# A change to a kernel

A Trainium2 kernel in raw Bass. Each change is traced through the code before it is run; then its result is given, and at the end why.

## The inputs

From the reference program:

~~~python
kernel_name = 'mk_gps_d4_gnn_r8_b511d7'
~~~

The reference program's inputs, by name, type and shape:

~~~text
x: float32 [512, 768]
src: int32 [8704]
dst: int32 [8704]
edge_attr_256: float32 [8704, 256]
edge_type_3: int32 [8704]
edge_type_4: int32 [8704]
L0_gnn_Wn: float32 [768, 768]
L0_gnn_bn: float32 [768]
L0_gnn_We: float32 [768, 256]
L0_gnn_be: float32 [768]
L0_gnn_W1: float32 [3, 768, 1536]
L0_gnn_b1: float32 [3, 768]
L0_gnn_ln_g: float32 [3, 768]
L0_gnn_ln_b: float32 [3, 768]
L0_gnn_W2: float32 [3, 768, 768]
L0_gnn_b2: float32 [3, 768]
L0_gnn_Wqkv: float32 [2304, 768]
L0_gnn_bqkv: float32 [2304]
L0_gnn_Wo: float32 [768, 768]
L0_gnn_bo: float32 [768]
L0_mix_qkv_w: float32 [2304, 768]
L0_mix_qkv_b: float32 [2304]
L0_mix_proj_w: float32 [768, 768]
L0_mix_proj_b: float32 [768]
L0_mix_rf: float32 [256, 96]
L0_ffn_Ws: float32 [768, 8]
L0_ffn_bs: float32 [8]
L0_ffn_W1: float32 [8, 768, 384]
L0_ffn_b1: float32 [8, 384]
L0_ffn_W2: float32 [8, 384, 768]
L0_ffn_b2: float32 [8, 768]
L1_gnn_W1: float32 [3, 768, 768]
L1_gnn_q1: float32 [768, 4]
L1_gnn_k1: float32 [768, 4]
L1_gnn_b1: float32 [768]
L1_gnn_W2: float32 [3, 768, 768]
L1_gnn_q2: float32 [768, 1]
L1_gnn_k2: float32 [768, 1]
L1_gnn_b2: float32 [768]
L1_mix_W_qkv: float32 [768, 2304]
L1_mix_W_proj: float32 [768, 768]
L1_mix_b_proj: float32 [768]
L1_mix_gamma: float32 [768]
L1_mix_beta: float32 [768]
L1_mix_random_features: float32 [256, 64]
L1_ffn_in_weight: float32 [384, 768]
L1_ffn_in_bias: float32 [384]
L1_ffn_out_weight: float32 [384, 768]
L2_gnn_W1: float32 [4, 768, 768]
L2_gnn_root1: float32 [768, 768]
L2_gnn_b1: float32 [768]
L2_gnn_W2: float32 [4, 768, 768]
L2_gnn_root2: float32 [768, 768]
L2_gnn_b2: float32 [768]
L2_gnn_W3: float32 [4, 768, 768]
L2_gnn_root3: float32 [768, 768]
L2_gnn_b3: float32 [768]
L2_mix_w_qkv: float32 [768, 2304]
L2_mix_w_proj: float32 [768, 768]
L2_mix_b_proj: float32 [768]
L2_ffn_Wg: float32 [768, 8]
L2_ffn_W1: float32 [8, 768, 384]
L2_ffn_b1: float32 [8, 384]
L2_ffn_W2: float32 [8, 384, 768]
L2_ffn_b2: float32 [8, 768]
L3_gnn_W_fc: float32 [64, 64]
L3_gnn_attn_l: float32 [12, 64]
L3_gnn_attn_r: float32 [12, 64]
L3_gnn_W_res: float32 [64, 64]
L3_mix_w_qkv: float32 [768, 2304]
L3_mix_w_proj: float32 [768, 768]
L3_mix_b_proj: float32 [768]
L3_ffn_gate_weight: float32 [16, 768]
L3_ffn_Wg: float32 [16, 3072, 768]
L3_ffn_Wu: float32 [16, 3072, 768]
L3_ffn_Wd: float32 [16, 768, 3072]
L3_ffn_Ws_g: float32 [1536, 768]
L3_ffn_Ws_u: float32 [1536, 768]
L3_ffn_Ws_d: float32 [768, 1536]
~~~

## The kernel

This version passes the check below. Parts that the changes do not touch are left out, as marked.

~~~python
import numpy as np
import concourse.bass as bass
from concourse import mybir
from contextlib import ExitStack, contextmanager
STOP = 8
N, D, P = 512, 768, 128
E, EC = 8704, 8704 // 128
KC, NT = D // P, N // P
H8, D8 = 8, 96
M_RF = 256
SLOT, RING = 1024, 6
NB = 4
ME, MF = 8, 384
NE, CAP, FX = 16, 64, 3072
NPAIR = NE // 2
FB, FC = FX // 512, FX // P
XSLOT, XRING = KC * 512, 6
SHARED = 1536
# ... lines 19 to 36 left out
    at, out = 0, {}
# ... lines 38 to 44 left out
        self.sem, self.known, self.found = sem, dict(known), known
        self.n, self.loop, self.final = 0, None, bool(known)
    def tick(self, label=None):
        self.n += 1
        if label is not None:
            self.found[label] = (self.n, self.loop[0] if self.loop else None)
        return 1
    def now(self, ahead=0):
        if not self.loop:
            return self.n + ahead
        name, it = self.loop
        return it * self.known.get(("step", name), 1) + (self.n + ahead)
    def at(self, label, back=0):
        n, name = self.known[label] if self.final else (1, None)
        if name is None:
            return n
        step, times = self.known[("step", name)], self.known[("times", name)]
        if Tally.around and Tally.around[0] == name:
            return Tally.around[1] * step + (n - back * step)
        return n + (times - 1) * step
def program(nc, io, tables):
# ... lines 66 to 68 left out
    with ctx:
        def sb(name, shape, dt=f32):
            return ctx.enter_context(nc.sbuf_tensor(name, list(shape), dt))
# ... lines 72 to 74 left out
        CNT, A_, B_, C_, D_, XN_, T_, QK_, PQ_, XT_, WR_, E_, F_, END = (
            0, 32, 44, 56, 68, 80, 92, 108, 116, 124, 136, 160, 172, 184)
        mem = sb("mem", [P, END * KB])
        def area(kb, a, b, c=None, rows=P):
            size = a * b * (c or 1)
            v = mem[0:rows, int(kb * KB):int(kb * KB) + size]
            if c is None:
                return v.rearrange("p (a b) -> p a b", a=a)
            return v.rearrange("p (a b c) -> p a b c", a=a, b=b)
# ... lines 84 to 90 left out
        XT, XN = chunks(XT_), chunks(XN_)
# ... lines 92 to 105 left out
        probs, probs_t = area(T_, NT, N), area(T_ + 8, NT, N)
        att96, h96 = heads96(C_), heads96(D_)
        pq0, pk0, kv0 = area(PQ_, 2, N), area(PQ_ + 4, NT, M_RF), area(E_, 2, 2 * D8)
        pq1, pk1, kv1 = area(PQ_, 2, 2, N), area(E_, NT, M_RF), area(F_, 2, 2, 2 * P)
        ktok = area(E_, NT, P)
        scores = area(T_, 3, NT, N)
        weights_t = [area(84, NT, N), area(CNT + 24, NT, N)]
        weights_t3 = area(D_, 3, NT, N)
        krow = area(PQ_, 3, N, rows=12)
        mask = [area(E_ + 8 * r, NT, N) for r in range(3)]
        hidden = chunks(A_, 24)
        scale_row = chunks(T_, ME)
        comb_t = area(PQ_, 1, N, rows=ME)[:, 0, :]
        shared_hidden = chunks(T_, SHARED // P)
        weights_g = [area(CNT + 8, NT, N), area(CNT + 16, NT, N)]
# ... lines 121 to 132 stand in the diff
        ident, ones = sb("ident", [P, P]), sb("ones", [P, P])
# ... lines 134 to 139 stand in the diff
        one_row, shift_row = sb("one_row", [1, P], bf16), sb("shift_row", [1, N], bf16)
        down8 = sb("down8", [P, ME])
        stat = sb("stat", [P, 256])
        logit, comb, gate_exp = sb("logit", [P, NT, ME]), sb("comb", [P, NT, ME]), sb("gate_exp", [P, NT, ME])
# ... lines 144 to 150 stand in the diff
        bank_full, bank_free, tile_free, x_tile_free, agg_done, act_done, dve_done, pool_done = (tally[n] for n in tally)
        w_in = [sem(f"w_in{i}") for i in range(RING)]
        x_tile_in = [sem(f"x_tile_in{i}") for i in range(XRING)]
        x_in, cols_in, small_in, edge_in = sem("x_in"), sem("cols_in"), sem("small_in"), sem("edge_in")
        feat_in = [sem(f"feat_in{i}") for i in range(4)]
        onehot_ready, onehot_used = sem("onehot_ready"), sem("onehot_used")
        spilled = [sem(f"spilled{r}") for r in range(REL4 + 1)]
        reloaded, out_done = [sem("reloaded4"), sem("reloaded1")], sem("out_done")
        def col(name, i, rows=P):
            at = cols_at[name] + i
            if isinstance(i, int):
                return cols[0:rows, at:at + 1]
            return cols[0:rows, bass.ds(at, 1)]
# ... lines 164 to 181 left out
        def _(sp):
            sp.dma_start(XT, io["xT"]).then_inc(x_in, 16)
# ... lines 184 to 186 left out
            with sp.Fori(0, io["weights"].shape[0] // RING - 1) as i:
                for s in range(RING):
                    sp.wait_ge(tile_free.sem, i * RING + (s + 1))
# ... lines 190 to 198 left out
            sp.dma_start(io["out"], XT).then_inc(out_done, 16)
            sp.wait_ge(out_done, 16)
        @block.gpsimd
        def _(pool):
            for n in range(4):
                pool.dma_start(edge_i[:, n, :], io["edges"][n]).then_inc(edge_in, 16)
            for name, shape in SMALL:
                pool.dma_start(small[name][tuple(slice(None) for _ in shape)], io[name]).then_inc(small_in, 16)
# ... lines 207 to 219 left out
            nc.gpsimd.memset(ones[:, :], 1.0).then_inc(pool_done.sem, pool_done.tick("zeros"))
            pool.wait_ge(pool_done.sem, pool_done.at("zeros"))
            nc.gpsimd.affine_select(out=ident[:, :], in_=ident[:, :], compare_op=ALU.not_equal, fill=1.0,
                                                   base=0, pattern=[[-1, P]], channel_multiplier=1).then_inc(pool_done.sem, pool_done.tick("ident"))
            pool.wait_ge(pool_done.sem, pool_done.at("ident"))
# ... lines 225 to 268 left out
        def _(pe):
            state = {"tile": 0, "x_tile": 0, "pending": None}
            def mm(out, lhsT, rhs, start=True, stop=True, last=False, transpose=False):
                if transpose:
                    ins = nc.tensor.transpose(out, lhsT, ident[0:lhsT.shape[0], 0:lhsT.shape[0]])
                else:
                    ins = nc.tensor.matmul(out, lhsT, rhs, start=start, stop=stop)
                if state["pending"] and not last:
                    ins.then_inc(state["pending"].sem, state["pending"].tick())
                    state["pending"] = None
                return ins
            def open_bank():
                if bank_full.loop or bank_full.n >= NB:
                    pe.wait_ge(bank_free.sem, bank_full.now(1 - NB))
                return bank[bank_full.n % NB]
            def group(out, pairs, last=True):
                pairs = list(pairs)
                for n, (lhsT, rhs) in enumerate(pairs):
                    end = n == len(pairs) - 1
                    ins = mm(out, lhsT, rhs, n == 0, end, last and end)
                return ins
            def take_tile():
                t = state["tile"]
                value = 16 * (t // RING + 1)
                if tile_free.loop:
                    name, it = tile_free.loop
                    value = it * (16 * (tile_free.known.get(("step", name), RING) // RING)) + value
                pe.wait_ge(w_in[t % RING], value)
                state["tile"] += 1
                return t % RING
# ... lines 299 to 303 left out
            def linear(label, n_out, tiles, moving, ready=None, width=P, extra=None):
                total = sum(n for n, _ in tiles) + (extra is not None)
                for m in range(n_out):
                    out = open_bank()[0:width, :]
                    k = 0
                    for n, rows in tiles:
                        slot = take_tile()
                        for j in range(n):
                            if m == 0 and ready:
                                ready(k)
                            k += 1
                            ins = mm(out, ring[0:rows, slot, j * width:(j + 1) * width], moving(k - 1),
                                     k == 1, k == total, k == total)
                        if k < total - (extra is not None):
                            state["pending"] = tile_free
                    if extra is not None:
                        ins = mm(out, ring[0:ME, slot, KC * P:KC * P + P], extra, False, True, True)
                    state["pending"] = tile_free
                    ins.then_inc(bank_full.sem, bank_full.tick((label, m)))
            def to_tokens(label, source, ready=None):
                blocks = [(t, m) for t in range(NT) for m in range(KC)]
                for n in range(KC):
                    out = open_bank()
                    for j, (t, m) in enumerate(blocks[4 * n:4 * n + 4]):
                        if ready and t == 0:
                            ready(m)
                        ins = mm(out[:, j * P:(j + 1) * P], source[:, m, t * P:(t + 1) * P], None, last=j == 3, transpose=True)
                    ins.then_inc(bank_full.sem, bank_full.tick((label, n)))
# ... lines 332 to 341 left out
            def after(what, label, back=0):
                return lambda k: pe.wait_ge(what.sem, what.at((label, k), back))
# ... lines 344 to 351 left out
            of = lambda source: (lambda k: source[:, k, :])
            WHOLE, BY96 = [(KC, P)], [(H8, D8)]
# ... lines 354 to 387 left out
                        pe.wait_ge(act_done.sem, act_done.at(("group", n - 2)))
# ... lines 389 to 396 left out
            pe.wait_ge(act_done.sem, act_done.at(("group", len(GROUPS) * len(PACKED) - 2)))
# ... lines 398 to 408 left out
            def softmax_attention():
# ... lines 410 to 412 left out
                for h in range(H8):
# ... lines 414 to 426 left out
                    for c in range(NT):
                        out = open_bank()
                        for t in range(NT):
                            ins = mm(out[:, t * P:(t + 1) * P], probs[:, t, c * P:(c + 1) * P], None,
                                     last=t == NT - 1, transpose=True)
# ... lines 432 to 504 left out
                    ins.then_inc(bank_full.sem, bank_full.tick((tag, "scale", e)))
# ... lines 506 to 570 left out
            def weights_transposed(tag, h, r, buf):
                pe.wait_ge(dve_done.sem, dve_done.at((tag, "diag", h)))
                for c in range(NT):
                    out = open_bank()
                    for t in range(NT):
                        ins = mm(out[:, t * P:(t + 1) * P], scores[:, buf, t, c * P:(c + 1) * P], diag[h % 2][:, t, :],
                                 last=t == NT - 1)
                    ins.then_inc(bank_full.sem, bank_full.tick((tag, "weights_t", h, r, c)))
            def rgat(which, source, tiles, ready, q, k):
                tag, heads, relations = which
                rows = [tokens(a) for a in (A_, B_, C_)]
# ... lines 582 to 612 left out
            def elu_attention():
# ... lines 614 to 616 left out
                for p in range(KC):
# ... lines 618 to 637 left out
                    for j in range(2):
                        out = open_bank()
                        mm(out[:, :], kv_diag[:, j, :], own[:, 0, :], last=True).then_inc(bank_full.sem, bank_full.tick(("e_out", p, j)))
                linear("proj2", KC, WHOLE, of(chunks(A_)), after(dve_done, "e_att"))
            def rgcn_layer(tag, ready):
                x_rows = tokens(T_)
# ... lines 644 to 656 left out
            if STOP >= 1:
                linear("nodes0", KC, WHOLE, x_n, after(dve_done, "ln0"))
                linear("edge_part", KC, [(2, P)], of(edge_sum_t), lambda k: pe.wait_ge(bank_free.sem, bank_free.at(("edge_sum_t", k))))
# ... lines 660 to 662 left out
                with loop(pe, "gnn0", 3, (bank_full, tile_free, agg_done)):
                    to_tokens("tok0", chunks(A_), lambda m: pe.wait_ge(dve_done.sem, dve_done.at(("nodes", m), 1)))
# ... lines 665 to 675 left out
            if STOP >= 3:
# ... lines 677 to 679 left out
                rgat(RGAT2, of(h96), BY96, lambda k: pe.wait_ge(dve_done.sem, dve_done.at((("rgat1", "elu"), k))), small["q2"], small["k2"])
# ... lines 681 to 694 left out
            def graph_attention():
                ft_t, ft_rows = chunks(B_), tokens(A_)
                for m in range(KC):
                    pe.wait_ge(dve_done.sem, dve_done.at(("ln6", m)))
                    out = open_bank()
                    mm(out[:, :], small["fc"][:, :], XN[:, m, :], last=True).then_inc(bank_full.sem, bank_full.tick(("ft", m)))
                to_tokens("ft_rows", ft_t, after(bank_free, "ft"))
                for m in range(KC):
                    out = open_bank()
                    mm(out[:, :], small["res"][:, :], XN[:, m, :], last=True).then_inc(bank_full.sem, bank_full.tick(("res", m)))
# ... lines 705 to 707 left out
                def aggregated(h):
                    out = open_bank()
                    m = h // 2
                    for c in range(NT):
                        pe.wait_ge(bank_free.sem, bank_free.at((tag, "weights_t", h, 0, c)))
                        ins = mm(out[:, :], ft_rows[:, c, m * P:(m + 1) * P], weights_g[h % 2][:, c, :],
# ... lines 714 to 721 left out
                    if h:
                        aggregated(h - 1)
                aggregated(heads - 1)
            def experts():
                out = open_bank()
                all_of(dve_done, "ln7")
                ins = group(out[0:NE, :], [(small["L3_gate"][:, k, :], XN[:, k, :]) for k in range(KC)])
                ins.then_inc(bank_full.sem, bank_full.tick("x_logit"))
                linear("shared_up", 2 * SHARED // P, WHOLE, x_n)
                linear("shared_down", KC, WHOLE * 2, of(shared_hidden), after(dve_done, "shared_hidden"))
                state["pending"] = None
                while state["tile"] % RING:
                    take_tile()
                to_tokens("x_rows", XN)
                for label, n in (("slots", 2), ("score", 1)):
                    out = open_bank()
                    pe.wait_ge(dve_done.sem, dve_done.at("x_slots"))
                    for t in range(NT):
# ... lines 740 to 752 stand in the diff
                                [(place[:, t, p * P:(p + 1) * P], score_of[:, t, :]) for t in range(NT)], p == NPAIR - 1)
                ins.then_inc(bank_full.sem, bank_full.tick("x_slot_score"))
                for p in range(NPAIR):
                    out = open_bank()
                    for t in range(NT):
                        ins = mm(out[:, t * P:(t + 1) * P], place[:, t, p * P:(p + 1) * P], None, last=t == NT - 1, transpose=True)
                    ins.then_inc(bank_full.sem, bank_full.tick(("x_place_t", p)))
                while bank_full.n % NB:
                    out = open_bank()
                    mm(out[:, 0:P], ones[:, :], ident[:, :], last=True).then_inc(bank_full.sem, bank_full.tick())
# ... lines 763 to 769 stand in the diff
                            out = open_bank()
                            slots = [take_x_tile(pair, tiles) for e in range(2)]
                            for k in range(KC):
                                for e, rows in enumerate(half_rows):
                                    ins = mm(out[rows, :], x_pair[:, k, rows], x_ring[:, slots[e], k * 512:(k + 1) * 512],
                                             k == 0, k == KC - 1, k == KC - 1)
                                    if k == KC - 1 and e == 0:
                                        ins.then_inc(x_tile_free.sem, x_tile_free.tick())
                            state["pending"] = x_tile_free
                            ins.then_inc(bank_full.sem, bank_full.tick((kind, b)))
                    for b in range(FB):
                        out = open_bank()
                        pe.wait_ge(dve_done.sem, dve_done.at(("x_h", b)))
                        for c in range(4):
                            ins = nc.tensor.transpose(out[:, c * P:(c + 1) * P], x_hidden[:, b, c * P:(c + 1) * P], ident[:, :])
                            if state["pending"]:
                                ins.then_inc(state["pending"].sem, state["pending"].tick())
                                state["pending"] = None
                        ins.then_inc(bank_full.sem, bank_full.tick(("x_h_t", b)))
                    for half in range(2):
                        out = open_bank()
                        for j in range(3):
                            slots = [take_x_tile(pair, tiles) for e in range(2)]
                            for k in range(8):
                                c = 8 * j + k
                                pe.wait_ge(bank_free.sem, bank_free.at(("x_h_t", c // 4)))
                                for e, rows in enumerate(half_rows):
                                    ins = mm(out[rows, 0:D // 2], x_hidden_t[:, c, rows],
                                             x_ring[:, slots[e], k * (D // 2):(k + 1) * (D // 2)], c == 0, c == FC - 1, k == 7)
                                    if k == 7 and e == 0:
# ... lines 800 to 811 stand in the diff
                linear("xq", KC, WHOLE, x_n)
                linear("xk", KC, WHOLE, x_n)
                linear("xv", KC, WHOLE, x_n)
                linear("proj3", KC, WHOLE, of(chunks(T_)), after(dve_done, "xy"))
            if STOP >= 8:
                norm_sums("ln7", XT, after(dve_done, "proj3_x"))
                experts()
        @block.scalar
        def _(act):
            ev_reader = [None, None]
            def filled():
                return bank[bank_free.n % NB]
            def linear(label, n_out, dst, func=ACT.Identity, bias=None, width=P, scale=1.0, before=None):
                for m in range(n_out):
                    act.wait_ge(bank_full.sem, bank_free.now(1))
                    src = filled()
                    if before:
                        before(m)
                    how = {} if bias is None else {"bias": bias(m)}
                    nc.scalar.activation(dst(m), src[0:width, :], func, scale=scale, **how).then_inc(bank_free.sem, bank_free.tick((label, m)))
            def residual(label, bias=None):
                for m in range(KC):
                    act.wait_ge(bank_full.sem, bank_free.now(1))
                    src = filled()
                    if ev_reader[m % 2]:
                        act.wait_ge(dve_done.sem, dve_done.at(ev_reader[m % 2]))
                    how = {} if bias is None else {"bias": bias(m)}
                    nc.scalar.activation(EV[:, m % 2, :], src[:, :], ACT.Identity, **how).then_inc(bank_free.sem, bank_free.tick((label, m)))
                    ev_reader[m % 2] = (label + "_x", m)
# ... lines 841 to 844 left out
            def to_tokens(label, dst):
                flat = dst.rearrange("p t f -> p (t f)")
                for n in range(KC):
                    act.wait_ge(bank_full.sem, bank_free.now(1))
                    nc.scalar.activation(flat[:, n * 4 * P:(n + 1) * 4 * P], filled()[:, :], ACT.Identity).then_inc(
                        bank_free.sem, bank_free.tick((label, n)))
            def norm(label, values):
# ... lines 852 to 855 left out
                nc.scalar.activation(rstd[:, :], bank[6][:, :], ACT.Sqrt, scale=1.0 / D, bias=eps_col[:, :]).then_inc(
                    act_done.sem, act_done.tick((label, "std")))
            def of(dst):
                return lambda m: dst[:, m, :]
# ... lines 860 to 868 left out
            for t in range(NT):
                nc.scalar.activation(edge_sum[:, t, :], bank[4 + t][:, 0:256], ACT.Identity).then_inc(act_done.sem, act_done.tick("edge_sum"))
# ... lines 871 to 873 left out
            def unweighted(p):
                high = (fresh[1], fresh[3], cnt[1])[p]
                nc.scalar.activation(high, high, ACT.Identity, scale=1.0 / PACK).then_inc(act_done.sem, act_done.tick(("unweighted", p)))
            for p in range(len(PACKED)):
                for g, (_, stop) in enumerate(GROUPS):
# ... lines 879 to 886 left out
                    for c in range(NT):
                        nc.scalar.activation(high[:, c, :], banks[c][:, :], ACT.Identity, scale=1.0 / PACK, bias=round_col[:, :]).then_inc(
                            act_done.sem, act_done.tick(("rounded", n)))
                        nc.scalar.activation(group_sum[:, c, :], banks[c][:, :], ACT.Identity, bias=shift_col[:, :]).then_inc(
                            act_done.sem, act_done.tick(("group", n)))
                    act.wait_ge(act_done.sem, act_done.at(("rounded", n)))
                    nc.scalar.activation(high, high, ACT.Identity, scale=float(PACK), bias=unround_col[:, :]).then_inc(
# ... lines 894 to 902 left out
            def softmax_attention():
# ... lines 904 to 910 left out
                for h in range(H8):
                    for t in range(NT):
                        act.wait_ge(bank_full.sem, bank_free.now(1))
                        src = filled()
# ... lines 915 to 924 left out
            def performer96():
# ... lines 926 to 938 left out
                for h in range(H8):
# ... lines 940 to 952 left out
                    src = filled()
# ... lines 954 to 967 left out
                    nc.scalar.activation(scale_row[:, e, :], filled()[:, :], ACT.Identity).then_inc(bank_free.sem, bank_free.tick((tag, "scale", e)))
                linear((tag, "up1"), ME * MF // P - KC, lambda m: hidden[:, KC + m, :], func, lambda m: col(bias, KC + m))
                residual(tag)
            def performer64():
# ... lines 972 to 981 left out
                for p in range(KC):
# ... lines 983 to 994 left out
                    for s in range(2):
                        half = slice(64 * s, 64 * s + 64)
# ... lines 997 to 1007 left out
            def edge_scores(tag, heads, h, r, buf):
                act.wait_ge(bank_full.sem, bank_free.now(1))
                src = filled()
# ... lines 1011 to 1017 left out
            def rgat(which, xr):
# ... lines 1019 to 1032 left out
                for h in range(heads):
                    for r in range(relations):
                        n = relations * h + r
                        for c in range(NT):
                            dst = weights_t[n % 2] if tag == "rgat1" else weights_t3[:, r]
                            act.wait_ge(bank_full.sem, bank_free.now(1))
                            src = filled()
# ... lines 1040 to 1057 left out
                if tag == "rgat2":
                    for m in range(KC):
                        act.wait_ge(bank_full.sem, bank_free.now(1))
                        src = filled()
                        ev_free(m % 2, ("rgat2_x", m))
                        nc.scalar.activation(EV[:, m % 2, :], src[:, :], ACT.Identity, bias=col("L1_gnn_b2", m)).then_inc(bank_free.sem, bank_free.tick((tag, "out", m)))
            def elu_attention():
# ... lines 1065 to 1073 left out
                for p in range(KC):
# ... lines 1075 to 1079 left out
                    src = filled()
                    for s in range(2):
                        half = slice(64 * s, 64 * s + 64)
# ... lines 1083 to 1090 left out
                    src = filled()
# ... lines 1092 to 1103 left out
            if STOP >= 1:
# ... lines 1105 to 1108 left out
                with loop(act, "gnn0", 3, (bank_free, act_done)) as layer:
# ... lines 1110 to 1113 left out
                    for m in range(KC):
                        act.wait_ge(dve_done.sem, dve_done.at(("lnh", m)))
                        nc.scalar.activation(chunks(B_)[:, m, :], chunks(B_)[:, m, :], ACT.Relu, bias=col("L0_gnn_ln_b", layer * KC + m), scale=col("L0_gnn_ln_g", layer * KC + m)).then_inc(act_done.sem, act_done.tick(("relu0", m)))
# ... lines 1117 to 1140 left out
            def graph_attention():
# ... lines 1142 to 1153 left out
                def aggregated(h):
                    half = slice(64 * (h % 2), 64 * (h % 2) + 64)
                    act.wait_ge(bank_full.sem, bank_free.now(1))
                    nc.scalar.activation(chunks(D_)[half, h // 2, :], filled()[half, :], ACT.Identity).then_inc(
# ... lines 1158 to 1173 left out
            def feature_mix():
                for j, (name, dst) in enumerate((("xq", A_), ("xk", B_))):
                    for m in range(KC):
                        act.wait_ge(bank_full.sem, bank_free.now(1))
                        nc.scalar.activation(chunks(dst)[:, m, :], filled()[:, :], ACT.Identity, accum_out=stat[:, 6 * j + m:6 * j + m + 1]).then_inc(bank_free.sem, bank_free.tick((name, m)))
# ... lines 1179 to 1182 left out
                residual("proj3", bias_of("L3_mix_b_proj"))
            def experts():
                act.wait_ge(dve_done.sem, dve_done.at(("xy", KC - 1)))
                for s in range(XRING):
                    act.dma_start(x_ring[:, s, :], io["experts"][s]).then_inc(x_tile_in[s], 16)
                act.wait_ge(bank_full.sem, bank_free.now(1))
                src = filled()
                nc.scalar.activation(choose[:, 1, :], src[0:NE, :], ACT.Sigmoid)
                nc.scalar.activation(choose[:, 0, :], src[0:NE, :], ACT.Identity).then_inc(bank_free.sem, bank_free.tick("x_logit"))
                for m in range(SHARED // P):
                    act.wait_ge(bank_full.sem, bank_free.now(1))
                    nc.scalar.activation(shared_hidden[:, m, :], filled()[:, :], ACT.Silu).then_inc(bank_free.sem, bank_free.tick(("shared_gate", m)))
                    act.wait_ge(bank_full.sem, bank_free.now(1))
                    src = filled()
                    ev_free(m % 2, ("shared_hidden", m))
                    nc.scalar.activation(EV[:, m % 2, :], src[:, :], ACT.Identity).then_inc(bank_free.sem, bank_free.tick(("shared_up", m)))
                residual("shared")
                to_tokens("x_rows", x_rows)
# ... lines 1201 to 1210 stand in the diff
                    act.wait_ge(bank_full.sem, bank_free.now(1))
                    nc.scalar.activation(place_t[:, p, :], filled()[:, :], ACT.Identity).then_inc(bank_free.sem, bank_free.tick(("x_place_t", p)))
                while bank_free.n % NB:
                    own = slice((bank_free.n % NB) * P, (bank_free.n % NB + 1) * P)
                    act.wait_ge(bank_full.sem, bank_free.now(1))
                    nc.scalar.activation(mean[:, own], filled()[:, 0:P], ACT.Identity).then_inc(bank_free.sem, bank_free.tick())
                for n in range(2):
# ... lines 1218 to 1223 stand in the diff
                            bank_free.sem, bank_free.tick(("x_gate", b)))
                        act.wait_ge(bank_full.sem, bank_free.now(1))
                        src = filled()
                        if b >= 2:
                            act.wait_ge(dve_done.sem, dve_done.at(("x_h", b - 2)))
                        nc.scalar.activation(EV[:, b % 2, :], src[:, :], ACT.Identity).then_inc(
                            bank_free.sem, bank_free.tick(("x_up", b)))
                    for b in range(FB):
                        act.wait_ge(bank_full.sem, bank_free.now(1))
                        nc.scalar.activation(x_hidden_t[:, 4 * b:4 * b + 4, :], filled()[:, :].rearrange("p (c s) -> p c s", c=4),
# ... lines 1234 to 1247 stand in the diff
                feature_mix()
            if STOP >= 8:
                norm("ln7", XN)
                experts()
        @block.vector
        def _(dve):
            v = nc.vector
            def add_up(label, x, m):
                if 1 <= m < KC - 1:
                    dve.wait_ge(dve_done.sem, dve_done.now())
                    v.tensor_tensor(mean[:, :], x[:, 0, :] if m == 1 else mean[:, :], x[:, m, :], ALU.add).then_inc(
                        dve_done.sem, dve_done.tick((label, "part")))
            def norm(label, src, dst):
                dve.wait_ge(agg_done.sem, agg_done.at((label, "sum")))
                for k in range(KC):
                    v.scalar_tensor_tensor(dst[:, k, :], bank[7][:, :], -1.0 / D, src[:, k, :], ALU.mult, ALU.add).then_inc(
                        dve_done.sem, dve_done.tick((label, "d", k)))
                dve.wait_ge(act_done.sem, act_done.at((label, "std")))
                v.reciprocal(rstd[:, :], rstd[:, :]).then_inc(dve_done.sem, dve_done.tick())
                dve.wait_ge(dve_done.sem, dve_done.now())
                for k in range(KC):
                    v.tensor_tensor(dst[:, k, :], dst[:, k, :], rstd[:, :], ALU.mult).then_inc(dve_done.sem, dve_done.tick((label, k)))
            def residual(label, full=None, before=None):
                for m in range(KC):
                    dve.wait_ge(bank_free.sem, bank_free.at((full or label, m)))
                    v.tensor_tensor(XT[:, m, :], XT[:, m, :], EV[:, m % 2, :], ALU.add).then_inc(dve_done.sem, dve_done.tick((label + "_x", m)))
                    if before:
                        add_up(before, XT, m)
# ... lines 1276 to 1283 left out
            v.tensor_copy(slot_iota[:, :], iota_i[:, 0:CAP]).then_inc(dve_done.sem, dve_done.tick())
            v.tensor_copy(edge_f[:, 0:2, :], edge_i[:, 0:2, :]).then_inc(dve_done.sem, dve_done.tick())
            for p, (first, second) in enumerate(PACKED):
# ... lines 1287 to 1291 left out
                v.tensor_tensor(edge_f[:, 2 + p, :], edge_f[:, 2 + p, :], edge_f[:, 5, :], ALU.add).then_inc(
# ... lines 1293 to 1315 left out
            for r in range(REL4):
# ... lines 1317 to 1319 left out
                else:
                    v.tensor_tensor(EV[:, 1, :], EV[:, 1, :], degree[r], ALU.add).then_inc(dve_done.sem, dve_done.tick())
# ... lines 1322 to 1330 left out
            for c in range(NT):
                own = slice(c * P, (c + 1) * P)
                v.tensor_tensor(EV[:, 0, own], ident[:, :], EV[:, 1, own], ALU.mult).then_inc(dve_done.sem, dve_done.tick())
# ... lines 1334 to 1394 left out
                    dve.wait_ge(bank_free.sem, bank_free.at((tag, "scale", e)))
# ... lines 1396 to 1520 left out
            if STOP >= 3:
# ... lines 1522 to 1529 left out
                for m in range(KC):
                    dve.wait_ge(bank_free.sem, bank_free.at(("rgat2", "out", m)))
                    v.tensor_tensor(XT[:, m, :], XT[:, m, :], EV[:, m % 2, :], ALU.add).then_inc(dve_done.sem, dve_done.tick(("rgat2_x", m)))
# ... lines 1533 to 1537 left out
            if STOP >= 5:
                norm("ln4", XT, XN)
                elu_attention()
                with loop(dve, "rgcn", 2, (dve_done,)):
                    dve.wait_ge(bank_free.sem, bank_free.at((("rgcn", "out"), KC - 1)))
                    for m in range(KC):
                        v.tensor_copy(XN[:, m, :], chunks(T_)[:, m, :]).then_inc(dve_done.sem, dve_done.tick((("rgcn", "x"), m)))
# ... lines 1545 to 1547 left out
            def graph_attention():
# ... lines 1549 to 1552 left out
                def joined(m):
                    x = chunks(D_)[:, m, :]
                    dve.wait_ge(bank_free.sem, bank_free.at((tag, "agg", 2 * m + 1)))
                    v.tensor_tensor(x, x, chunks(C_)[:, m, :], ALU.add).then_inc(dve_done.sem, dve_done.tick())
                    dve.wait_ge(dve_done.sem, dve_done.now())
                    v.scalar_tensor_tensor(XT[:, m, :], x, 0.0, XT[:, m, :], ALU.max, ALU.add).then_inc(
# ... lines 1559 to 1567 left out
            def feature_mix():
                q, k, val, kk, y = chunks(A_), chunks(B_), chunks(C_), chunks(D_), chunks(T_)
                dve.wait_ge(dve_done.sem, dve_done.now())
                for j, (name, x, dst) in enumerate((("xq", q, y), ("xk", k, kk))):
                    for m in range(KC):
                        dve.wait_ge(bank_free.sem, bank_free.at((name, m)))
                        at = 12 + 6 * j + m
                        v.tensor_tensor_reduce(out=dst[:, m, :], in0=x[:, m, :], in1=x[:, m, :], scale=1.0, scalar=0.0,
                                                    op0=ALU.mult, op1=ALU.add, accum_out=stat[:, at:at + 1]).then_inc(dve_done.sem, dve_done.tick("x_squares"))
# ... lines 1577 to 1588 left out
                v.tensor_scalar(sums, sums, float(N), None, ALU.add).then_inc(dve_done.sem, dve_done.tick())
# ... lines 1590 to 1600 left out
            def experts():
# ... lines 1602 to 1606 left out
                for n in range(CAP // 8):
                    v.max(stat[0:NE, 0:8], logits).then_inc(dve_done.sem, dve_done.tick())
                    dve.wait_ge(dve_done.sem, dve_done.now())
                    v.match_replace(logits, stat[0:NE, 0:8], logits, -BIG).then_inc(dve_done.sem, dve_done.tick())
                    dve.wait_ge(dve_done.sem, dve_done.now())
                v.tensor_scalar(taken, logits, -BIG, None, ALU.is_equal).then_inc(dve_done.sem, dve_done.tick())
                dve.wait_ge(dve_done.sem, dve_done.now())
                v.tensor_tensor_scan(logits, ranks, taken, 0.0, ALU.mult, ALU.add).then_inc(dve_done.sem, dve_done.tick())
                dve.wait_ge(dve_done.sem, dve_done.now())
                v.tensor_tensor(taken, taken, logits, ALU.mult).then_inc(dve_done.sem, dve_done.tick())
                dve.wait_ge(dve_done.sem, dve_done.now())
                v.tensor_scalar(taken, taken, -1.0, None, ALU.add).then_inc(dve_done.sem, dve_done.tick("x_slots"))
                for m in range(SHARED // P):
                    dve.wait_ge(bank_free.sem, bank_free.at(("shared_up", m)))
                    v.tensor_tensor(shared_hidden[:, m, :], shared_hidden[:, m, :], EV[:, m % 2, :], ALU.mult).then_inc(dve_done.sem, dve_done.tick(("shared_hidden", m)))
                residual("shared")
                dve.wait_ge(bank_free.sem, bank_free.at(("x_slots", 0)))
                for t in range(NT):
# ... lines 1625 to 1639 stand in the diff
                feature_mix()
            if STOP >= 8:
                norm("ln7", XT, XN)
                experts()
            dve.wait_ge(dve_done.sem, dve_done.now())
            v.tensor_copy(stat[:, 0:1], stat[:, 0:1]).then_inc(dve_done.sem, dve_done.tick("result"))
# ... lines 1646 to 1650 left out
def weight_tiles(w, width_out=P, rows=P, rest=None):
    k, n = w.shape
    blocks = k // rows
# ... lines 1654 to 1781 left out
    return {"experts": expert_tiles(a)} if STOP >= 8 else {}
~~~

## The check

Each version is built for the chip and then run in the instruction-level simulator with its race detector on. The run must end, and the outputs must be finite and agree with the reference within bounds. A version can fail by a data race, a semaphore race, a deadlock, NaN or inf, wrong values, a read of memory that it has not written, or a refusal by the build. The simulator fills memory that was never written with NaN and refuses most reads of bytes that still belong to an earlier tile. The race detector takes semaphore waits and drains, with what follows from them, as order. Queue order serves between TensorE's matmuls and transposes, except in the row-tile case below; on another engine it does not order a compute instruction's write after an earlier compute instruction's read, whatever the distance. It also counts as data races, when nothing orders them, two engines on one PSUM bank and 32-partition quadrant, reads included; two matmuls from different row tiles of one tiling mode into one bank and quadrant; and two Pool instructions in which different Q7 cores both read or both write the same 16 partitions, the cores being counted from each operand's start partition. A wait on an engine's compute instruction covers its earlier compute instructions. Most reads of SBUF or PSUM bytes last written under another tensor's name are refused, padding included.

## Change 1, to the kernel above

~~~diff
--- before.py
+++ after.py
@@ -121,12 +121,11 @@
         x_ring = area(0, XRING, XSLOT)
         place_t = area(72, NPAIR, N)
         x_rows = tokens(T_)
-        x_hidden, x_hidden_t = area(T_, FB, 512), area(T_ + 12, FC, P)
+        x_hidden, x_hidden_t = area(WR_, FB, 512), area(WR_ + 12, FC, P)
         choose = area(PQ_, 4, N, rows=NE)
         x_pair = area(PQ_, KC, P)
-        x_slots = area(WR_, KC, NE * CAP)
         place = area(E_, NT, NE * CAP)
-        x_out = area(E_, NPAIR, D)
+        x_out = area(F_ + 4, 1, D)[:, 0, :]
         cols_at, n_cols = column_starts()
         cols = sb("cols", [P, n_cols])
         small = {name: sb(name, shape) for name, shape in SMALL}
@@ -134,6 +133,7 @@
         neg_half, neg_half_pair = sb("neg_half", [P, M_RF]), sb("neg_half_pair", [P, 2, M_RF])
         EV = sb("EV", [P, 2, N])
         mean, rstd = sb("mean", [P, N]), sb("rstd", [P, N])
+        x_back = [mean[:, :], rstd[:, :]]
         diag = [buf[:, :].rearrange("p (t d) -> p t d", t=NT) for buf in (mean, rstd)]
         degree = [EV[:, 0, :], mean[:, :], rstd[:, :], area(F_, 1, N)[:, 0, :]]
         eps_col, shift_col, round_col, unround_col = (sb(n, [P, 1]) for n in ("eps_col", "shift_col", "round_col", "unround_col"))
@@ -144,7 +144,7 @@
         kv_diag = sb("kv_diag", [P, 2, P])
         slot_iota = sb("slot_iota", [P, CAP])
         slot_of, score_of = sb("slot_of", [P, NT, NE]), sb("score_of", [P, NT, NE])
-        slot_score = sb("slot_score", [P, NPAIR * NE])
+        slot_score, pair_score = sb("slot_score", [P, NPAIR * NE]), sb("pair_score", [P, 1])
         bank = [ctx.enter_context(nc.psum_tensor(f"bank{i}", [P, 512], f32)) for i in range(8)]
         tally = {n: Tally(sem(n), tables.setdefault(n, {})) for n in
                  ("bank_full", "bank_free", "tile_free", "x_tile_free", "agg_done", "act_done", "dve_done", "pool_done")}
@@ -740,13 +740,7 @@
                         ins = mm(out[:, t * NE:(t + 1) * NE], choose[:, n, t * P:(t + 1) * P], None, last=t == NT - 1, transpose=True)
                     ins.then_inc(bank_full.sem, bank_full.tick(("x_" + label, 0)))
                 all_of(bank_free, "x_rows")
-                for m in range(KC):
-                    for half in range(2):
-                        out = open_bank()
-                        pe.wait_ge(dve_done.sem, dve_done.at("x_place"))
-                        some = slice(half * 512, half * 512 + 512)
-                        ins = group(out[:, :], [(x_rows[:, t, m * P:(m + 1) * P], place[:, t, some]) for t in range(NT)])
-                        ins.then_inc(bank_full.sem, bank_full.tick(("x_gather", m, half)))
+                pe.wait_ge(dve_done.sem, dve_done.at("x_place"))
                 out = open_bank()
                 for p in range(NPAIR):
                     ins = group(out[:, p * NE:(p + 1) * NE],
@@ -763,7 +757,13 @@
                 pe.wait_ge(bank_free.sem, bank_free.at(("x_place_t", NPAIR - 1)))
                 tiles = 2 * (2 * FB + FB)
                 with loop(pe, "pairs", NPAIR, (bank_full, x_tile_free)) as pair:
-                    pe.wait_ge(dve_done.sem, dve_done.at("x_pair"))
+                    for j in range(2):
+                        out = open_bank()
+                        for m in range(3 * j, 3 * j + 3):
+                            ins = group(out[:, m % 3 * P:(m % 3 + 1) * P],
+                                        [(x_rows[:, t, m * P:(m + 1) * P], place[:, t, bass.ds(pair * P, P)]) for t in range(NT)], m % 3 == 2)
+                        ins.then_inc(bank_full.sem, bank_full.tick(("x_gather", j)))
+                    pe.wait_ge(bank_free.sem, bank_free.at(("x_gather", 1)))
                     half_rows = [slice(CAP * e, CAP * e + CAP) for e in range(2)]
                     for b in range(FB):
                         for kind in ("x_gate", "x_up"):
@@ -800,12 +800,14 @@
                                         ins.then_inc(x_tile_free.sem, x_tile_free.tick())
                             state["pending"] = x_tile_free
                         ins.then_inc(bank_full.sem, bank_full.tick(("x_down", half)))
-                    mm(bank[7][:, 0:1], ones[:, :], ident[:, 0:1])
-                for m in range(KC):
-                    out = open_bank()
                     pe.wait_ge(bank_free.sem, bank_free.at(("x_down", 1)))
-                    ins = group(out[:, :], [(x_out[:, p, m * P:(m + 1) * P], place_t[:, p, :]) for p in range(NPAIR)])
-                    ins.then_inc(bank_full.sem, bank_full.tick(("experts", m)))
+                    for m in range(KC):
+                        out = open_bank()
+                        if state["pending"]:
+                            mm(bank[7][:, 0:1], ones[:, :], ident[:, 0:1])
+                        ins = mm(out[:, :], x_out[:, m * P:(m + 1) * P],
+                                 place_t[:, bass.ds(pair, 1), :].rearrange("p a n -> p (a n)"), last=True)
+                        ins.then_inc(bank_full.sem, bank_full.tick(("experts", m)))
             if STOP >= 7:
                 norm_sums("ln6", XT, after(dve_done, "moe2_x"))
                 graph_attention()
@@ -1201,10 +1203,6 @@
                 for label, dst in (("slots", slot_of), ("score", score_of)):
                     act.wait_ge(bank_full.sem, bank_free.now(1))
                     nc.scalar.activation(dst[:, :, :], filled()[:, 0:NT * NE].rearrange("p (t e) -> p t e", t=NT), ACT.Identity).then_inc(bank_free.sem, bank_free.tick(("x_" + label, 0)))
-                for m in range(KC):
-                    for half in range(2):
-                        act.wait_ge(bank_full.sem, bank_free.now(1))
-                        nc.scalar.activation(x_slots[:, m, half * 512:half * 512 + 512], filled()[:, :], ACT.Identity).then_inc(bank_free.sem, bank_free.tick(("x_gather", m, half)))
                 act.wait_ge(bank_full.sem, bank_free.now(1))
                 nc.scalar.activation(slot_score[:, :], filled()[:, 0:NPAIR * NE], ACT.Identity).then_inc(bank_free.sem, bank_free.tick("x_slot_score"))
                 for p in range(NPAIR):
@@ -1218,6 +1216,10 @@
                     ev_free(n, None)
                 act.wait_ge(bank_free.sem, bank_free.at("x_slot_score"))
                 with loop(act, "pairs", NPAIR, (bank_free, act_done)) as pair:
+                    for j in range(2):
+                        act.wait_ge(bank_full.sem, bank_free.now(1))
+                        nc.scalar.activation(x_pair[:, 3 * j:3 * j + 3, :], filled()[:, 0:3 * P].rearrange("p (c s) -> p c s", c=3),
+                                             ACT.Identity).then_inc(bank_free.sem, bank_free.tick(("x_gather", j)))
                     for b in range(FB):
                         act.wait_ge(bank_full.sem, bank_free.now(1))
                         nc.scalar.activation(x_hidden[:, b, :], filled()[:, :], ACT.Silu).then_inc(
@@ -1234,14 +1236,13 @@
                                              ACT.Identity).then_inc(bank_free.sem, bank_free.tick(("x_h_t", b)))
                     for half in range(2):
                         act.wait_ge(bank_full.sem, bank_free.now(1))
-                        src = filled()
-                        for e in range(2):
-                            rows = slice(CAP * e, CAP * e + CAP)
-                            ins = nc.scalar.activation(
-                                x_out[rows, bass.ds(pair, 1), half * (D // 2):(half + 1) * (D // 2)].rearrange("p a f -> p (a f)"),
-                                src[rows, 0:D // 2], ACT.Identity, scale=slot_score[rows, bass.ds(pair * (NE + 2) + e, 1)])
-                        ins.then_inc(bank_free.sem, bank_free.tick(("x_down", half)))
-                residual("experts")
+                        act.wait_ge(dve_done.sem, dve_done.at("pair_score"))
+                        nc.scalar.activation(x_out[:, half * (D // 2):(half + 1) * (D // 2)], filled()[:, 0:D // 2], ACT.Identity,
+                                             scale=pair_score[:, :]).then_inc(bank_free.sem, bank_free.tick(("x_down", half)))
+                    for m in range(KC):
+                        act.wait_ge(bank_full.sem, bank_free.now(1))
+                        act.wait_ge(dve_done.sem, dve_done.at(("experts_x", m - 2) if m >= 2 else ("experts_x", m + KC - 2), m < 2))
+                        nc.scalar.activation(x_back[m % 2], filled()[:, :], ACT.Identity).then_inc(bank_free.sem, bank_free.tick(("experts", m)))
             if STOP >= 7:
                 norm("ln6", XN)
                 graph_attention()
@@ -1625,15 +1626,21 @@
                     slots = place[:, t, :].rearrange("p (e s) -> p e s", e=NE)
                     v.tensor_tensor(slots, slot_iota[:, :].rearrange("p (a s) -> p a s", a=1).to_broadcast([P, NE, CAP]),
                                          slot_of[:, t, :].rearrange("p (e a) -> p e a", a=1).to_broadcast([P, NE, CAP]), ALU.is_equal).then_inc(dve_done.sem, dve_done.tick("x_place"))
-                dve.wait_ge(bank_free.sem, bank_free.at(("x_gather", KC - 1, 1)))
+                dve.wait_ge(bank_free.sem, bank_free.at("x_slot_score"))
                 with loop(dve, "pairs", NPAIR, (dve_done,)) as pair:
-                    dve.wait_ge(bank_full.sem, bank_full.at(("x_up", FB - 1), 1))
-                    v.tensor_copy(x_pair, x_slots[:, :, bass.ds(pair * P, P)]).then_inc(dve_done.sem, dve_done.tick("x_pair"))
+                    for e in range(2):
+                        rows = slice(CAP * e, CAP * e + CAP)
+                        v.tensor_copy(pair_score[rows, :], slot_score[rows, bass.ds(pair * (NE + 2) + e, 1)]).then_inc(
+                            dve_done.sem, dve_done.tick("pair_score"))
                     for b in range(FB):
                         dve.wait_ge(bank_free.sem, bank_free.at(("x_up", b)))
                         v.tensor_tensor(x_hidden[:, b, :], x_hidden[:, b, :], EV[:, b % 2, :], ALU.mult).then_inc(
                             dve_done.sem, dve_done.tick(("x_h", b)))
-                residual("experts")
+                    dve.wait_ge(dve_done.sem, dve_done.now())
+                    for m in range(KC):
+                        dve.wait_ge(bank_free.sem, bank_free.at(("experts", m)))
+                        v.tensor_tensor(XT[:, m, :], XT[:, m, :], x_back[m % 2], ALU.add).then_inc(
+                            dve_done.sem, dve_done.tick(("experts_x", m)))
             if STOP >= 7:
                 norm("ln6", XT, XN)
                 graph_attention()
~~~

### Trace

1. The diff, in order.
 - x_hidden moves to WR_, x_hidden_t to WR_+12. x_slots goes. x_out becomes one [128,768] area at F_+4.
 - x_back names mean and rstd. pair_score [P,1] is a new tensor.
 - PE: the twelve gather groups before the loop go, and one x_place wait stays. Inside the pair loop come two gather banks, a bank_free wait, and six "experts" matmuls with the dummy bank-7 matmul.
 - ACT: the x_slots copies go. The loop gains x_pair copies, one scaled x_out copy per half, and six copies to x_back.
 - DVE: the x_pair copy goes. The loop gains pair_score copies and XT adds, replacing residual("experts").

2. Layout in KiB. x_ring is 6*3072*4 bytes, 0..72. place_t is 8*512*4 bytes, 72..88. x_rows is 92..104. x_pair is 116..119, XT 124..136, x_hidden 136..148, x_hidden_t 148..160, and place (4*1024*4 bytes) 160..176. x_out is 176..179. None of the buffers live in the loop overlap. x_rows and place now have to survive all eight trips; the old x_hidden covered x_rows and the old x_out covered place, and both have moved away.

3. Can a weight DMA still land in 136..160? PE runs `while state["tile"] % RING: take_tile()`, so it waits for the last tile of each slot before the x_rows transposes. ACT first writes x_hidden after a bank_full tick from a much later PE instruction. The old x_slots filled the same 24 KiB. Readers of the ring precede that tick on PE. Ordered.

4. Bank rotation. A loop body with static `bank[n % NB]` needs a step divisible by 4. PE ticks per trip: gather 2, gate and up 12, x_h_t 6, x_down 2, experts 6, total 28. ACT mirrors 2+12+6+2+6 = 28. The padding loops before it align both counters, whatever the removed twelve groups changed. The rotation holds.

5. Gather values. For j=0, m=0,1,2 fill columns 0..127, 128..255, 256..383; for j=1, m=3,4,5 do the same. Each group has four matmuls over t. Does the second group's start flag spoil the first? The Trainium skill's PSUM page says `first_mm` clears bits over the bank, not data, and the first group is already complete, so its sums stay. ACT copies 384 columns to chunks 3j..3j+2. `bass.ds(pair * P, P)` gives columns 0, 384 and 896 at trips 0, 3 and 7; the last ends at 1024. Slots are laid out (e s) with 64 each, so the pair's two experts are right.

6. Reads of place and x_rows. PE waits for "x_place", whose stored value is the last t's tick, and for all x_rows ticks. Both waits stand before the loop and the data does not change afterward.

7. x_pair. On trip 0 ACT writes over choose (116..124). DVE's last work on choose precedes "x_slots", on which PE waited; PE's transposes precede the gather tick. PE then waits for `("x_gather", 1)` before using x_pair. On trip 1 the overwrite follows a tick that PE issued after all of trip 0's gate and up matmuls. Ordered both ways.

8. Pending increments. After the last x_down tile `state["pending"]` is x_tile_free. At m=0 of experts the bank-7 matmul is not `last`, so it takes the increment and pending becomes None; later m skip it. The next trip's gather finds None, which matches the single trace of the body. Increments per trip: 12*2 + 6*2 = 36, equal to `tiles`. Bank 7's readers were in ln7, long ordered before.

9. pair_score. DVE writes rows 0..63 and 64..127 from columns 18*pair+e: 0 and 1 on trip 0, 126 and 127 on trip 7, inside 128. slot_score is covered by the "x_slot_score" wait. ACT waits for the second tick of the label. Could trip 1's write overtake trip 0's ACT reads? DVE waited for bank_free at ("experts",5), later on ACT than both x_down reads. No. The [P,1] fp32 scale is legal on ScalarE, and all 128 rows are written.

10. x_out. ACT writes both halves, and PE waits for ("x_down",1) before reading. The next overwrite follows a later PE tick. Bytes 176..179 belong to mem, so no foreign name enters; their older users lie behind the engine chain.

11. x_back. DVE's step is 2+6+6 = 14. On trip 0, m=0 waits for experts_x 4, position 13, less 14: base-1, already met. m=1 waits for base. For m=2, ACT waits for experts_x 0. On trips 3 and 7, m=0 and 1 wait for the previous trip's m=4 and 5. Would a padding write to mean, if the loops emit one, be ordered before trip 0's copy? PE had waited for later bank_free ticks before the tick ACT waits on, so yes. rstd's last reader, DVE in ln7, is likewise behind the pair_score wait.

12. XT adds. Before the six adds DVE runs `dve.wait_ge(dve_done.sem, dve_done.now())`, which covers the previous trip's adds and, on trip 0, residual("shared"). Each add waits for its own experts tick. The final "result" tick follows a wait on now(), so the output DMA sees all sums.

13. Deadlock. PE experts m=4 needs experts 0 freed; ACT frees it after step 11's met wait. ACT m=2 needs DVE's add 0, which needs only that free. DVE finishes x_h first, and PE already required those. No cycle. EV on trip 1: ACT's write for b=0 follows the x_up tick, after PE waited for every x_h.

14. x_hidden and x_hidden_t reuse on the next trip follows PE ticks after the transposes and x_down matmuls. Per pair, experts computes x_out^T @ place_t[pair], summed in XT over eight pairs, the same sum as the old PSUM group apart from fp32 order.

15. Operands: PE now uses register offsets on moving reads, with dim 0 untouched; place_t's index 0..7 stays in range. SBUF growth is one [P,1] tensor. The loop helper and take_x_tile are left out, but their printed uses agree.

16. Forecast: nothing above ends in a fault. The riskiest new access is ACT's write to mean/rstd across trips, closed by the `("experts_x", m + KC - 2), m < 2` wait. Residual doubt lies with register-offset PE operands in the build. A pass is expected.

Verdict before the run: it passes the check (chance of passing: 88 in 100).

### Result

The version failed with a data race.

~~~text
RaceCondition: Single-core race (core 0)
READ(score_of) without proper synchronization with prior op WRITE(score_of) which is Activation instruction #1430, but this READ is only synchronized with Activation instructions through #1429.
Prior Instruction I-11722 : ACT Activation wait:S[bank_full]>=975 out=[dt.float32@score_of_set:[[64, 128], [1, 64]]] in=[dt.float32@bank2_set:[[512, 128], [1, 64]], 0, 1, 0] func=ActivationFunctionType.Identity  update:S[bank_free]++1
Current Instruction I-8211 :  PE Matmult wait:S[bank_free]>=972 out=[dt.float32@bank3_set:[[512, 128], [1, 16]]] in=[dt.float32@score_of_set:[[64, 128], [1, 16]], dt.float32@mem_set+40960:[[47104, 128], [1, 128]]] start_tensor_calc=True stop_tensor_calc=False tile_size=(128, 128) tile_position=(0, 0) 
~~~

## Trying a fix

The PE matmul of the x_slot_score group reads score_of after waiting only for bank_free >= 972. ACT writes score_of in #1430, after bank_full 975. The ticks run x_rows up to 973, ("x_slots", 0) 974 and ("x_score", 0) 975, so open_bank, at count 975, waits for 975 + 1 - 4 = 972. The x_rows wait reaches 973, and "x_place" reaches 974 through DVE's wait for ("x_slots", 0). Nothing reaches 975. The twelve removed x_gather groups used to raise open_bank's threshold to 984 before this read, and steps 4 and 6 missed what their removal took away. PE has to wait for ("x_score", 0) before the group; one wait beside "x_place" covers all eight pairs. slot_of needs none: DVE reads it behind its own wait.

~~~diff
--- before.py
+++ after.py
@@ -741,4 +741,5 @@
                     ins.then_inc(bank_full.sem, bank_full.tick(("x_" + label, 0)))
                 all_of(bank_free, "x_rows")
+                pe.wait_ge(bank_free.sem, bank_free.at(("x_score", 0)))
                 pe.wait_ge(dve_done.sem, dve_done.at("x_place"))
                 out = open_bank()
~~~

The new wait asks for bank_free 975, the increment of the very activation that writes score_of, so the read is ordered. PE has already issued bank_full 975 by then and ACT needs nothing later from PE, so no deadlock arises; counts and space stay as they were. The remaining risk is a second race inside the rewritten pair loop, which the first message may hide. The order of mean, rstd, x_out and pair_score recounts cleanly. Chance of passing: 87 in 100.

The patched version passed the check.

The run confirms that the added wait orders the `score_of` read and that the check finds no second fault in the pair loop; the patched version was not run on a chip. It cures the fault with one real dependency. PE may no longer start the slot-score group before ACT's score copy is done, and the change stays whole. The same wait just before `for p in range(NPAIR):` in the slot-score group would serve too.

## Why change 1 failed

The rule is that a read on one engine of what another engine wrote needs order from semaphore waits and drains, with what follows from them, direct or through other engines, such as a wait that reaches the write's own increment or a later one of that engine on a compute instruction or a drain. It comes from the message and the Trainium skill's architecture page, which calls unsynchronised access a real hazard. Before the change, bank rotation alone protected the read, by accident. A chip could read `score_of` before the scores are in it (inferred, not run).

The trace in hindsight. Step 6 is true in what it states but stops short. It says "PE waits for "x_place", whose stored value is the last t's tick, and for all x_rows ticks" and checks only place and x_rows. The group after those waits also reads `score_of[:, t, :]`, an operand visible in the printed group, and no step named its writer or wait. Step 9 took slot_score as covered by the "x_slot_score" wait without tracing what fed that group.

Step 4 followed the removal of twelve groups only into bank rotation. It did not list the bank_free waits that left with their `open_bank()` calls. The order was there to count: score is the group just before slot_score, and `now(1 - NB)` stops three groups short of the last one issued.

The counts of 28 banks, 36 tile increments and a DVE step of 14 per trip hold. The false step is 16: "nothing above ends in a fault" rested on reads that no step had checked, and the riskiest access was the old read of `score_of`, not ACT's write to mean and rstd. Its doubt about register-offset operands was misplaced too: the patched version was built with them and passed.

To carry over. When groups that rotate through PSUM banks are removed or moved, recompute the bank_free value that each following group waits for, and check it against the tick of every SBUF operand that group reads, because the rotation may have been the only ordering.
